# Three-layer compressed interaction network over embeddings, with a top MLP

A Trainium2 kernel in raw Bass, and a series of changes to it. Each change is traced through the code, then its result is given.

The batch of 512 is taken in 16 blocks of 32 samples, each block in four tiles of 128 rows. Pool gathers embedding rows, SP passes them through DRAM into x0t and pairs, and the tensor engine forms layer 0 in ps0 and, per tile, ten groups of layer 1 in the psd and psa banks. The vector engine multiplies and accumulates the "d" groups into slot 0 of parts; the scalar engine scales the "a" groups into prods, which Pool adds into slot 1, and directly into slots 2 and 3. finish_tile sums parts into cur1, the tensor engine turns cur1 and x0d into grams, and after the blocks layer 2 and the MLP reuse the weight and product buffers. Counting semaphores with explicit waits order all of it.

## The inputs

The reference program's inputs, by name, type and shape:

~~~text
dense_ctx: float32 [512, 16]
ids: int32 [512, 39]
tbl_0: float32 [1000, 16]
tbl_1: float32 [125000, 16]
tbl_2: float32 [125000, 16]
tbl_3: float32 [1250, 16]
tbl_4: float32 [12500, 16]
tbl_5: float32 [12500, 16]
tbl_6: float32 [12500, 16]
tbl_7: float32 [1000, 16]
tbl_8: float32 [12500, 16]
tbl_9: float32 [1000, 16]
tbl_10: float32 [1000, 16]
tbl_11: float32 [12500, 16]
tbl_12: float32 [125000, 16]
tbl_13: float32 [1000, 16]
tbl_14: float32 [12500, 16]
tbl_15: float32 [1250, 16]
tbl_16: float32 [125000, 16]
tbl_17: float32 [1250, 16]
tbl_18: float32 [1000, 16]
tbl_19: float32 [1000, 16]
tbl_20: float32 [12500, 16]
tbl_21: float32 [1000, 16]
tbl_22: float32 [1250, 16]
tbl_23: float32 [1250, 16]
tbl_24: float32 [125000, 16]
tbl_25: float32 [1250, 16]
tbl_26: float32 [1000, 16]
tbl_27: float32 [12500, 16]
tbl_28: float32 [1250, 16]
tbl_29: float32 [1000, 16]
tbl_30: float32 [12500, 16]
tbl_31: float32 [1000, 16]
tbl_32: float32 [1250, 16]
tbl_33: float32 [12500, 16]
tbl_34: float32 [125000, 16]
tbl_35: float32 [125000, 16]
tbl_36: float32 [1250, 16]
tbl_37: float32 [1000, 16]
tbl_38: float32 [1250, 16]
W_top1: float32 [400, 512]
b_top1: float32 [512]
W_top2: float32 [512, 256]
b_top2: float32 [256]
W_top3: float32 [256, 1]
L0_rec_f0: float32 [1521, 128]
L0_rec_f1: float32 [4992, 128]
L0_rec_f2: float32 [4992, 128]
~~~

## The kernel

This version passes the check below.

~~~python
from contextlib import ExitStack
import concourse.bass as bass
from concourse import mybir
F32 = mybir.dt.float32
F32R = mybir.dt.float32r
I32 = mybir.dt.int32
ALU = mybir.AluOpType
ACT = mybir.ActivationFunctionType
AX = mybir.AxisListType
B, F, D = 512, 39, 16
M = 128
BB = 32
NBLK = B // BB
COLS = BB * D
TILES = 4
TB = BB // TILES
SHIFTS = (F + 1) // 2
SPT = 3
L0T = -(-SHIFTS // SPT)
ROWS = SPT * F
FPC = 4
CH = -(-F // FPC)
GF = 4
NG = -(-F // GF)
FX = F + 1
PATTERN = ["adaadadaad", "adaadadaad", "adaadadaad", "adaadadaad"]
DIRECT = 2
D_RING, A_RING, P_RING = 2, 3, 4
D_OFF = [sum(p.count("d") for p in PATTERN[:t]) for t in range(TILES + 1)]
A_OFF = [sum(p.count("a") for p in PATTERN[:t]) for t in range(TILES + 1)]
ND, NA = D_OFF[TILES], A_OFF[TILES]
assert ND % D_RING == 0 and NA % A_RING == 0
P_OFF = [A_OFF[t] - DIRECT * t for t in range(TILES + 1)]
NP = P_OFF[TILES]
assert NP % P_RING == 0
ADD_OFF = [P_OFF[t] - t for t in range(TILES + 1)]
NADD = ADD_OFF[TILES]
Z0_AT = {(0, 0): [2], (0, 2): [3], (0, 3): [4], (1, 1): [5], (1, 2): [6]}
L0_AT = {(0, 6): 0, (0, 8): 1, (1, 1): 2, (1, 4): 3, (1, 7): 4, (2, 0): 6, (2, 3): 5}
Z0_AT_FIRST = {(0, 2): [0], (0, 3): [1, 2], (1, 1): [3, 4], (1, 2): [5], (1, 3): [6]}
L0_AT_FIRST = {(1, 2): 0, (1, 4): 1, (1, 6): 2, (1, 9): 3, (2, 1): 4, (2, 2): 6, (2, 4): 5}
WARMING = 3
SPLIT = [2, 3, 4, 5]
ON_POOL = SPLIT[0]
L0_END = 5
NS = len(SPLIT)
ZL_POOL_AT = (0, 1)
ZL_POOL_AT_FIRST = (1, 0)
ZH_AT = {(0, 3): 2, (0, 5): 3, (1, 0): 4, (1, 2): 5}
ZL_AT = {(0, 3): 3, (1, 0): 4, (1, 3): 5}
ZH_AT_FIRST = {(1, 1): 2, (1, 3): 3, (1, 4): 4, (1, 5): 5}
ZL_AT_FIRST = {(1, 2): 3, (1, 3): 4, (2, 0): 5}
assert all(sorted(at.values()) == SPLIT for at in (ZH_AT, ZH_AT_FIRST))
CUR0_AT, SUM_AT = (2, 3), (2, 3)
HIGH_AT = {(2, 4): 0, (3, 0): 1, (3, 2): 2}
SCALARS_AT = {(2, 5): 0, (3, 1): 1, (3, 3): 2}
LOW_AT = {(2, 3): 0, (3, 1): 1, (3, 2): 2}
EARLY_Z0_AT = {(3, 2): 0, (3, 3): 1}
FIRST_PIECES = [(0, 1), (1, 3), (3, 5), (5, L0T)]
GATHERS_AT = [0, 4, 3, 3]
GATHERS_AT_FIRST = [0, 0, 5, 5]
LAST = BB * (F - FPC * (CH - 1))
assert BB * FPC == 128 and SHIFTS % FPC == 0
SCR_DMAS, LOAD_DMAS = 3, 4
W2_EARLY = 28
W2_CHUNK, W2_RING = 7, 3
W2_CHUNKS = [(f, min(f + W2_CHUNK, F)) for f in range(0, F, W2_CHUNK)]
W2_AHEAD = 3
L2_RING = 4
assert W2_EARLY % W2_CHUNK == 0 and W2_RING * W2_CHUNK * M + L2_RING * B <= F * M
def adds_before_free(p):
    t = max(t for t in range(TILES) if P_OFF[t] <= p)
    return ADD_OFF[t] + max(p - P_OFF[t], 1)
def starts(b):
    return isinstance(b, int) and b == 0
def build(nc, tables, ids, w0a, w0b, w1, w2, wt1, bt1, wt2, bt2, wt3, dense, mask, ident, out):
    scratch = nc.dram_tensor("x0_rows", (F + SHIFTS, BB, D), F32, kind="Internal").ap()
    scr_rows = scratch.rearrange("f b d -> f (b d)")
    H1T, H2T = wt1.shape[1] // 128, wt2.shape[1] // 128
    with ExitStack() as ctx:
        def sb(name, shape, dt=F32):
            return ctx.enter_context(nc.sbuf_tensor(name, shape, dt))
        def sem(name):
            return ctx.enter_context(nc.semaphore(name))
        w1h = sb("w1h", [128, F * M], F32R)
        w1l = sb("w1l", [128, F * M], F32R)
        w0s = sb("w0s", [128, L0T, M])
        wt1_sb = sb("wt1_sb", [128, 4, H1T * 128])
        w0h = sb("w0h", [128, NS * M], F32R)
        w0l = sb("w0l", [128, NS * M], F32R)
        wt3_sb = sb("wt3_sb", [128, H2T])
        bt1_sb = sb("bt1_sb", [128, H1T])
        bt2_sb = sb("bt2_sb", [128, H2T])
        mask_sb = sb("mask_sb", [128, TB])
        ident_sb = sb("ident_sb", [128, ROWS])
        ids_sb = sb("ids_sb", [128, (NBLK + 1) * CH], I32)
        base_sb = ids_sb[:, NBLK * CH:(NBLK + 1) * CH]
        idx = sb("idx", [128, CH], I32)
        idx_first = sb("idx_first", [128, 2, CH], I32)
        emb = sb("emb", [128, CH, D])
        emb_first = sb("emb_first", [128, 2, CH, D])
        x0t = sb("x0t", [128, COLS])
        pairs = sb("pairs", [128, L0T, COLS])
        z0h = sb("z0h", [128, NS * COLS], F32R)
        z0l = sb("z0l", [128, NS * COLS], F32R)
        x1f = sb("x1f", [128, COLS])
        x1h = sb("x1h", [128, COLS], F32R)
        x1l = sb("x1l", [128, COLS], F32R)
        x0c = sb("x0c", [128, TILES, FX])
        prods = sb("prods", [128, P_RING, GF * M])
        parts = sb("parts", [128, 2, 2 + DIRECT, GF * M])
        cur1 = sb("cur1", [128, 2, M])
        x0d = sb("x0d", [128, 2, TB, FX])
        gram = sb("gram", [128, FX, B])
        s0 = sb("s0", [128, B])
        graw = gram[:, :, :].rearrange("p f b -> p (f b)")
        w1raw = graw[:, 0:F * M]
        w0braw = graw[:, F * M:F * M + L0T * M].rearrange("p (t m) -> p t m", m=M)
        w2early = pairs[:, :, :].rearrange("p t n -> p (t n)")
        w2late = prods[:, :, :].rearrange("p k n -> p (k n)")[:, 0:(F - W2_EARLY) * M]
        h1 = prods[:, 0:H1T, :]
        h2 = parts[:, 0, 0:H2T, :]
        wt2_sb = parts[:, 1, 0:H1T * H2T * 128 // B, :].rearrange("p a n -> p (a n)").rearrange("p (k n) -> p k n", k=H1T)
        dense_sb = x0t[0:16, :]
        s2 = x1f
        y_sb = s0[0:1, :]
        def lanes(w, j):
            at = 2 * M * (j // 2) + j % 2
            return w[:, at:at + 2 * M - 1:2]
        def w2_slot(w, i):
            at = M * W2_CHUNK * (i % W2_RING)
            return w[:, at:at + M * (W2_CHUNKS[i][1] - W2_CHUNKS[i][0])]
        def gram_slot(w, f):
            at = M * W2_CHUNK * W2_RING + B * (f % L2_RING)
            return w[:, at:at + B]
        def w2_part(a, b):
            if b <= W2_EARLY:
                return w2early[:, M * a:M * b]
            return w2late[:, M * (a - W2_EARLY):M * (b - W2_EARLY)]
        psd = [ctx.enter_context(nc.psum_tensor(f"psd{i}", [128, 512], F32)) for i in range(D_RING)]
        psa = [ctx.enter_context(nc.psum_tensor(f"psa{i}", [128, 512], F32)) for i in range(A_RING)]
        ps0 = ctx.enter_context(nc.psum_tensor("ps0", [128, 512], F32))
        pst = ctx.enter_context(nc.psum_tensor("pst", [128, 512], F32))
        psg = ctx.enter_context(nc.psum_tensor("psg", [128, 512], F32))
        ids_in, w0_in, w1_in, const_in, mlp_in, wt2_in, w2a_in, w2b_in = (
            sem(n) for n in ("ids_in", "w0_in", "w1_in", "const_in", "mlp_in", "wt2_in", "w2a_in", "w2b_in"))
        w0_summed = sem("w0_summed")
        w1h_ready = sem("w1h_ready")
        w1l_ready = sem("w1l_ready")
        ones_ready = sem("ones_ready")
        idx_ready = sem("idx_ready")
        gathered_first = [sem(f"gathered_first{i}") for i in range(2)]
        gathered = sem("gathered")
        scr_written = sem("scr_written")
        loaded = sem("loaded")
        loaded_first = [sem(f"loaded_first{i}") for i in range(len(FIRST_PIECES) - 1)]
        z0_ready = sem("z0_ready")
        w0h_ready = sem("w0h_ready")
        w0l_ready = sem("w0l_ready")
        z0h_ready = sem("z0h_ready")
        z0l_ready = sem("z0l_ready")
        z0l_pool = sem("z0l_pool")
        l0_done = sem("l0_done")
        tr_done = sem("tr_done")
        x1f_ready = sem("x1f_ready")
        x1h_ready = sem("x1h_ready")
        x1l_ready = sem("x1l_ready")
        x0c_ready = sem("x0c_ready")
        y_d = sem("y_d")
        y_a = sem("y_a")
        acc_steps = sem("acc_steps")
        act_prods = sem("act_prods")
        pool_adds = sem("pool_adds")
        c1_ready = sem("c1_ready")
        x0d_ready = sem("x0d_ready")
        g2_done = sem("g2_done")
        g2_copied = sem("g2_copied")
        w2h_ready = sem("w2h_ready")
        w2l_pool = sem("w2l_pool")
        gh_ready = sem("gh_ready")
        gl_dve = sem("gl_dve")
        l2_steps = sem("l2_steps")
        s2_ready = sem("s2_ready")
        h1_done = sem("h1_done")
        h1_ready = sem("h1_ready")
        h2_done = sem("h2_done")
        h2_ready = sem("h2_ready")
        y_done = sem("y_done")
        y_ready = sem("y_ready")
        stored = sem("stored")
        block = ctx.enter_context(nc.Block())
        @block.sync
        def _(sp):
            def rows_at(row, parts, n):
                return bass.AP(scr_rows.tensor, row * COLS, [[D, parts], [FPC * COLS, n], [1, D]])
            def rows_to_dram(b):
                src = emb
                if starts(b):
                    src = emb_first[:, 0, :, :]
                    sp.wait_ge(gathered_first[0], 16 * CH)
                elif isinstance(b, int) and b == 1:
                    src = emb_first[:, 1, :, :]
                    sp.wait_ge(gathered_first[1], 16 * CH)
                    sp.wait_ge(loaded, 16 * LOAD_DMAS)
                    for done in loaded_first:
                        sp.wait_ge(done, 16 * SPT)
                else:
                    sp.wait_ge(gathered, 16 * CH * (b - 1))
                    sp.wait_ge(loaded, 16 * LOAD_DMAS * b)
                sp.dma_start(rows_at(0, 128, CH - 1), src[:, 0:CH - 1, :]).then_inc(scr_written, 16)
                sp.dma_start(rows_at(FPC * (CH - 1), LAST, 1), src[0:LAST, CH - 1:CH, :]).then_inc(scr_written, 16)
                sp.dma_start(rows_at(F, 128, SHIFTS // FPC), src[:, 0:SHIFTS // FPC, :]).then_inc(scr_written, 16)
            def load_rows(b):
                sp.wait_ge(scr_written, 16 * SCR_DMAS * (b + 1))
                sp.wait_ge(l0_done, b)
                sp.wait_ge(tr_done, b)
                src = bass.AP(scr_rows.tensor, 0, [[0, SPT], [COLS, F], [1, COLS]])
                sp.dma_start(x0t[0:ROWS, :], src).then_inc(loaded, 16)
                for k in range(SPT):
                    n = len(range(k, SHIFTS, SPT))
                    src = bass.AP(scr_rows.tensor, k * COLS, [[COLS, F], [SPT * COLS, n], [1, COLS]])
                    sp.dma_start(pairs[F * k:F * k + F, 0:n, :], src).then_inc(loaded, 16)
            def load_first_rows():
                sp.wait_ge(scr_written, 16 * SCR_DMAS)
                src = bass.AP(scr_rows.tensor, 0, [[0, SPT], [COLS, F], [1, COLS]])
                sp.dma_start(x0t[0:ROWS, :], src).then_inc(loaded, 16)
                for (first, end), done in zip(FIRST_PIECES, [loaded, *loaded_first]):
                    for k in range(SPT):
                        n = min(end, len(range(k, SHIFTS, SPT))) - first
                        src = bass.AP(scr_rows.tensor, (k + SPT * first) * COLS, [[COLS, F], [SPT * COLS, n], [1, COLS]])
                        sp.dma_start(pairs[F * k:F * k + F, first:first + n, :], src).then_inc(done, 16)
            sp.dma_start(ids_sb[:, :], ids).then_inc(ids_in, 16)
            sp.dma_start(w0s[0:ROWS, :, :], w0a).then_inc(w0_in, 16)
            sp.dma_start(w0braw[F:ROWS, 0, :], w0b[F:ROWS, 0, :]).then_inc(w0_in, 16)
            sp.dma_start(w0braw[0:ROWS, 1:L0T, :], w0b[:, 1:L0T, :]).then_inc(w0_in, 16)
            sp.dma_start(w1raw.rearrange("g (f m) -> g f m", m=M), w1.rearrange("(f g) m -> g f m", g=128)).then_inc(w1_in, 16)
            rows_to_dram(0)
            load_first_rows()
            rows_to_dram(1)
            load_rows(1)
            rows_to_dram(2)
            load_rows(2)
            with sp.Fori(1, NBLK - 2) as b:
                rows_to_dram(b + 2)
                load_rows(b + 2)
            w2v = w2.rearrange("(f g) m -> g f m", g=128)
            sp.dma_start(wt1_sb[:, 0:3, :], wt1[0:384, :].rearrange("(k p) n -> p k n", p=128)).then_inc(mlp_in, 16)
            sp.dma_start(wt1_sb[0:16, 3, :], wt1[384:400, :]).then_inc(mlp_in, 16)
            sp.wait_ge(l0_done, NBLK)
            sp.dma_start(w2early.rearrange("g (f m) -> g f m", m=M), w2v[:, 0:W2_EARLY, :]).then_inc(w2a_in, 16)
            sp.wait_ge(tr_done, NBLK)
            sp.dma_start(dense_sb, dense).then_inc(mlp_in, 16)
            sp.wait_ge(pool_adds, NBLK * NADD)
            sp.dma_start(w2late.rearrange("g (f m) -> g f m", m=M), w2v[:, W2_EARLY:F, :]).then_inc(w2b_in, 16)
            sp.wait_ge(c1_ready, NBLK * TILES)
            sp.dma_start(wt2_sb, wt2.rearrange("(k p) n -> p k n", p=128)).then_inc(wt2_in, 16)
            sp.wait_ge(y_ready, 1)
            sp.dma_start(out.rearrange("b o -> o b"), y_sb[:, :]).then_inc(stored, 16)
            sp.wait_ge(stored, 16)
        @block.gpsimd
        def _(pool):
            def row_numbers(b, at):
                pool.wait_ge(scr_written, 16 * SCR_DMAS * b)
                pool.tensor_tensor(idx[:, :], ids_sb[:, at], base_sb, ALU.add).then_inc(idx_ready, 1)
            def gather(c):
                n = BB * min(FPC, F - FPC * c)
                pool.indirect_dma_start(emb[0:n, c, :], None, tables,
                                        bass.IndirectOffsetOnAxis(idx[0:n, c:c + 1], 0)).then_inc(gathered, 16)
            def block_of(b, ahead, gather_ahead, at=None):
                c = 0
                gathers = GATHERS_AT_FIRST if starts(b) else GATHERS_AT
                first_tile = min(t for t in range(TILES) if gathers[t])
                for t in range(TILES):
                    T = b * TILES + t
                    n_adds = ADD_OFF[t + 1] - ADD_OFF[t]
                    for k in range(max(n_adds, gathers[t])):
                        if gather_ahead and t == first_tile - 1 and k == n_adds - 1:
                            row_numbers(b + 3, at)
                        if k == 1:
                            pool.wait_ge(x0c_ready, T + 1)
                            if t >= 2 or not starts(b):
                                pool.wait_ge(g2_done, T - 1)
                            pool.tensor_tensor(x0d[:, t % 2, :, :],
                                               x0c[:, t, :].unsqueeze(1).to_broadcast([128, TB, FX]),
                                               mask_sb[:, :].unsqueeze(2).to_broadcast([128, TB, FX]),
                                               ALU.mult).then_inc(x0d_ready, 1)
                        if k < n_adds:
                            p = P_OFF[t] + k + 1
                            if k == 0:
                                if t >= 2 or not starts(b):
                                    pool.wait_ge(c1_ready, T - 1)
                            else:
                                pool.wait_ge(pool_adds, b * NADD + ADD_OFF[t] + k)
                            pool.wait_ge(act_prods, b * NA + A_OFF[t] + k + 2)
                            first = prods[:, (p - 1) % P_RING, :] if k == 0 else parts[:, t % 2, 1, :]
                            if gather_ahead and t == first_tile and k == 0:
                                pool.wait_ge(idx_ready, b + 4)
                            pool.tensor_tensor(parts[:, t % 2, 1, :], first, prods[:, p % P_RING, :],
                                               ALU.add).then_inc(pool_adds, 1)
                        if ahead and (t, k) == (ZL_POOL_AT_FIRST if starts(b) else ZL_POOL_AT):
                            pool.wait_ge(z0h_ready, b * NS + 1)
                            pool.tensor_tensor(z0l[0:ROWS, 0:COLS], pairs[0:ROWS, ON_POOL, :],
                                               z0h[0:ROWS, 0:COLS].bitcast(F32), ALU.subtract).then_inc(z0l_pool, 1)
                        if gather_ahead and k < gathers[t]:
                            gather(c)
                            c += 1
            pool.wait_ge(ids_in, 16)
            for b in range(2):
                pool.tensor_tensor(idx_first[:, b, :], ids_sb[:, b * CH:b * CH + CH], base_sb, ALU.add).then_inc(idx_ready, 1)
                pool.wait_ge(idx_ready, b + 1)
                for c in range(CH):
                    n = BB * min(FPC, F - FPC * c)
                    pool.indirect_dma_start(emb_first[0:n, b, c, :], None, tables,
                                            bass.IndirectOffsetOnAxis(idx_first[0:n, b, c:c + 1], 0)
                                            ).then_inc(gathered_first[b], 16)
            pool.tensor_tensor(idx[:, :], ids_sb[:, 2 * CH:3 * CH], base_sb, ALU.add).then_inc(idx_ready, 1)
            pool.memset(x0c[:, :, F:FX], 1.0).then_inc(ones_ready, 1)
            pool.wait_ge(idx_ready, 3)
            for c in range(CH):
                gather(c)
            pool.wait_ge(ones_ready, 1)
            pool.wait_ge(const_in, 16 * 5)
            block_of(0, True, True, slice(3 * CH, 4 * CH))
            with pool.Fori(1, NBLK - 3) as b:
                block_of(b, True, True, bass.ds((b + 3) * CH, CH))
            block_of(NBLK - 3, True, False)
            block_of(NBLK - 2, True, False)
            block_of(NBLK - 1, False, False)
            for i in range(len(W2_CHUNKS)):
                pool.wait_ge(w2h_ready, i + 1)
                if i >= W2_RING:
                    pool.wait_ge(l2_steps, W2_CHUNKS[i - W2_RING][1])
                pool.tensor_tensor(w2_slot(w1l, i), w2_part(*W2_CHUNKS[i]), w2_slot(w1h, i).bitcast(F32),
                                   ALU.subtract).then_inc(w2l_pool, 1)
        @block.vector
        def _(dve):
            def z0(b, k):
                if k == 0:
                    dve.wait_ge(loaded, 16 * LOAD_DMAS * (b + 1))
                if starts(b):
                    for (first, end), done in zip(FIRST_PIECES[1:], loaded_first):
                        if k == first:
                            dve.wait_ge(done, 16 * SPT)
                rows = F * len(range(SPT * k, min(SPT * k + SPT, SHIFTS)))
                dve.tensor_tensor(pairs[0:rows, k, :], x0t[0:rows, :], pairs[0:rows, k, :], ALU.mult).then_inc(z0_ready, 1)
            def pair_low_part(b, k):
                i = SPLIT.index(k)
                dve.wait_ge(z0h_ready, (b - 1) * NS + i + 1)
                c = slice(COLS * i, COLS * i + COLS)
                dve.tensor_tensor(z0l[0:ROWS, c], pairs[0:ROWS, k, :], z0h[0:ROWS, c].bitcast(F32),
                                  ALU.subtract).then_inc(z0l_ready, 1)
            def low_part(b, t):
                dve.wait_ge(x1h_ready, b * TILES + t + 1)
                c = slice(128 * t, 128 * t + 128)
                dve.tensor_tensor(x1l[:, c], x1f[:, c], x1h[:, c].bitcast(F32), ALU.subtract).then_inc(x1l_ready, 1)
            def sum_cur0(b, at):
                dve.wait_ge(x1f_ready, b + 1)
                dve.tensor_reduce(s0[:, at], x1f[:, :].rearrange("p (b d) -> p b d", d=D), AX.X, ALU.add)
            def finish_tile(T, t):
                if not isinstance(T, int) or T >= 2:
                    dve.wait_ge(g2_done, T - 1)
                dve.tensor_reduce(cur1[:, t % 2, :],
                                  parts[:, t % 2, :, :].rearrange("p k (j m i) -> p m (k j) i", m=M, i=2),
                                  AX.XY, ALU.add).then_inc(c1_ready, 1)
            def block_of(b, ahead, ahead2, at=None):
                for t in range(TILES):
                    T = b * TILES + t
                    groups = [g for g in range(NG) if PATTERN[t][g] == "d"]
                    for n, g in enumerate(groups):
                        d = D_OFF[t] + n
                        y = psd[d % D_RING]
                        G = b * ND + d
                        dve.wait_ge(y_d, G + 1)
                        if n == 0:
                            dve.wait_ge(x0c_ready, T + 1)
                            dve.tensor_tensor(parts[:, t % 2, 0, :].rearrange("p (j m i) -> p j i m", m=M, i=2),
                                              y[:, :].rearrange("p (j i m) -> p j i m", m=M, i=2),
                                              x0c[:, t, GF * g:GF * g + GF].rearrange("p (j i) -> p j i", i=2)
                                              .unsqueeze(3).to_broadcast([128, GF // 2, 2, M]),
                                              ALU.mult).then_inc(acc_steps, 2)
                        else:
                            nf = min(GF, F - GF * g)
                            for j in range(nf):
                                if j == 0:
                                    dve.wait_ge(acc_steps, 2 * G - 1)
                                if j == 2:
                                    dve.wait_ge(acc_steps, 2 * G)
                                acc = lanes(parts[:, t % 2, 0, :], j)
                                op = dve.scalar_tensor_tensor(acc, y[:, M * j:M * j + M],
                                                              x0c[:, t, GF * g + j:GF * g + j + 1], acc,
                                                              ALU.mult, ALU.add)
                                if j in (1, nf - 1):
                                    op.then_inc(acc_steps, 1)
                        if n == 0:
                            tp = (t - 1) % TILES
                            bp = b if t else b - 1
                            if t or not starts(b):
                                dve.wait_ge(act_prods, bp * NA + A_OFF[tp + 1])
                                dve.wait_ge(pool_adds, bp * NADD + ADD_OFF[tp + 1])
                                dve.wait_ge(acc_steps, 2 * (bp * ND + D_OFF[tp + 1]))
                                finish_tile(T - 1, tp)
                        if t == 1 and n == 3:
                            low_part(b, TILES - 1)
                        z0_at = Z0_AT_FIRST if starts(b) else Z0_AT
                        if ahead:
                            for k in z0_at.get((t, n), []):
                                z0(b + 1, k)
                            zl_at = ZL_AT_FIRST if starts(b) else ZL_AT
                            if (t, n) in zl_at:
                                pair_low_part(b + 1, zl_at[t, n])
                        if ahead and (t, n) == SUM_AT:
                            sum_cur0(b + 1, at)
                        if ahead and (t, n) in LOW_AT:
                            low_part(b + 1, LOW_AT[t, n])
                        if ahead2 and (t, n) in EARLY_Z0_AT:
                            z0(b + 2, EARLY_Z0_AT[t, n])
            dve.memset(w0braw[0:F, 0, :], 0.0).then_inc(w0_summed, 1)
            dve.wait_ge(w0_summed, 1)
            dve.wait_ge(w0_in, 48)
            dve.tensor_tensor(w0s[0:ROWS, :, :], w0s[0:ROWS, :, :], w0braw[0:ROWS, :, :], ALU.add).then_inc(w0_summed, 1)
            split_w0 = w0s[0:ROWS, SPLIT[0]:SPLIT[-1] + 1, :].rearrange("p t m -> p (t m)")
            dve.wait_ge(w0h_ready, 1)
            dve.tensor_tensor(w0l[0:ROWS, :], split_w0, w0h[0:ROWS, :].bitcast(F32), ALU.subtract).then_inc(w0l_ready, 1)
            third = F * M // 3
            for k in range(3):
                c = slice(k * third, (k + 1) * third)
                dve.wait_ge(w1h_ready, k + 1)
                dve.tensor_tensor(w1l[:, c], w1raw[:, c], w1h[:, c].bitcast(F32), ALU.subtract).then_inc(w1l_ready, 1)
            for k in range(L0T):
                z0(0, k)
            for t in range(3):
                low_part(0, t)
            sum_cur0(0, slice(0, BB))
            block_of(0, True, True, slice(BB, 2 * BB))
            with dve.Fori(1, NBLK - 2) as b:
                block_of(b, True, True, bass.ds((b + 1) * BB, BB))
            block_of(NBLK - 2, True, False, slice((NBLK - 1) * BB, NBLK * BB))
            block_of(NBLK - 1, False, False)
            dve.wait_ge(act_prods, NBLK * NA)
            dve.wait_ge(pool_adds, NBLK * NADD)
            dve.wait_ge(acc_steps, 2 * NBLK * ND)
            finish_tile(NBLK * TILES - 1, TILES - 1)
            for f in range(F):
                dve.wait_ge(gh_ready, f + 1)
                if f >= L2_RING:
                    dve.wait_ge(l2_steps, f - L2_RING + 1)
                dve.tensor_tensor(gram_slot(w1l, f), gram[:, f, :], gram_slot(w1h, f).bitcast(F32),
                                  ALU.subtract).then_inc(gl_dve, 1)
        @block.scalar
        def _(act):
            def load_cur0(b):
                act.wait_ge(l0_done, b + 1)
                if not starts(b):
                    act.wait_ge(x1l_ready, b * TILES)
                act.activation(x1f[:, :], ps0[:, :], ACT.Copy).then_inc(x1f_ready, 1)
                act.wait_ge(x1f_ready, b + 1)
            def pair_high_part(b, k):
                i = SPLIT.index(k)
                act.wait_ge(z0_ready, b * L0T + k + 1)
                act.wait_ge(l0_done, b)
                c = slice(COLS * i, COLS * i + COLS)
                act.activation(z0h[0:ROWS, c], pairs[0:ROWS, k, :], ACT.Copy).then_inc(z0h_ready, 1)
            def high_part(b, t):
                c = slice(128 * t, 128 * t + 128)
                if not starts(b):
                    act.wait_ge(y_d, (b - 1) * ND + D_OFF[t + 1])
                act.activation(x1h[:, c], x1f[:, c], ACT.Copy).then_inc(x1h_ready, 1)
            def scalars(b, t):
                act.wait_ge(tr_done, b + 1)
                if not starts(b):
                    act.wait_ge(acc_steps, 2 * ((b - 1) * ND + D_OFF[t + 1]))
                    act.wait_ge(x0d_ready, (b - 1) * TILES + t + 1)
                act.activation(x0c[:, t, 0:F], pst[:, ROWS * t:ROWS * t + F], ACT.Copy).then_inc(x0c_ready, 1)
            def gram_out(T, at):
                act.wait_ge(g2_done, T + 1)
                act.activation(gram[:, :, at], psg[:, 0:TB * FX].rearrange("p (b f) -> p f b", f=FX),
                               ACT.Copy).then_inc(g2_copied, 1)
            def block_of(b, ahead):
                for t in range(TILES):
                    T = b * TILES + t
                    groups = [g for g in range(NG) if PATTERN[t][g] == "a"]
                    for n, g in enumerate(groups):
                        a = A_OFF[t] + n
                        y = psa[a % A_RING]
                        act.wait_ge(y_a, b * NA + a + 1)
                        if n == 0:
                            act.wait_ge(x0c_ready, T + 1)
                        if n < len(groups) - DIRECT:
                            p = P_OFF[t] + n
                            dst = prods[:, p % P_RING, :]
                            if p >= P_RING:
                                act.wait_ge(pool_adds, b * NADD + adds_before_free(p - P_RING))
                            elif not starts(b):
                                act.wait_ge(pool_adds, (b - 1) * NADD + adds_before_free(p - P_RING + NP))
                        else:
                            dst = parts[:, t % 2, 2 + n - (len(groups) - DIRECT), :]
                            if t >= 2 or not starts(b):
                                act.wait_ge(c1_ready, T - 1)
                        for j in range(GF):
                            op = act.activation(lanes(dst, j), y[:, M * j:M * j + M], ACT.Copy,
                                                scale=x0c[:, t, GF * g + j:GF * g + j + 1])
                        op.then_inc(act_prods, 1)
                        if n == 1 and (t >= 2 or not starts(b)):
                            at = (slice((T - 2) * TB, (T - 1) * TB) if isinstance(T, int)
                                  else bass.ds((T - 2) * TB, TB))
                            gram_out(T - 2, at)
                        zh_at = ZH_AT_FIRST if starts(b) else ZH_AT
                        if ahead and (t, n) in zh_at:
                            pair_high_part(b + 1, zh_at[t, n])
                        if t == 0 and n == 0:
                            high_part(b, 3)
                        if t == 0 and n == 2:
                            scalars(b, 3)
                        if ahead:
                            if (t, n) == CUR0_AT:
                                load_cur0(b + 1)
                            if (t, n) in HIGH_AT:
                                high_part(b + 1, HIGH_AT[t, n])
                            if (t, n) in SCALARS_AT:
                                scalars(b + 1, SCALARS_AT[t, n])
            act.dma_start(ident_sb[0:ROWS, :], ident).then_inc(const_in, 16)
            act.dma_start(mask_sb[:, :], mask).then_inc(const_in, 16)
            act.dma_start(bt1_sb[:, :], bt1).then_inc(const_in, 16)
            act.dma_start(bt2_sb[:, :], bt2).then_inc(const_in, 16)
            act.dma_start(wt3_sb[:, :], wt3).then_inc(const_in, 16)
            split_w0 = w0s[0:ROWS, SPLIT[0]:SPLIT[-1] + 1, :].rearrange("p t m -> p (t m)")
            act.wait_ge(w0_summed, 2)
            act.activation(w0h[0:ROWS, :], split_w0, ACT.Copy).then_inc(w0h_ready, 1)
            act.wait_ge(w1_in, 16)
            third = F * M // 3
            for k in range(3):
                c = slice(k * third, (k + 1) * third)
                act.activation(w1h[:, c], w1raw[:, c], ACT.Copy).then_inc(w1h_ready, 1)
            load_cur0(0)
            for t in range(3):
                high_part(0, t)
            act.wait_ge(w1l_ready, 3)
            for t in range(3):
                scalars(0, t)
            block_of(0, True)
            with act.Fori(1, NBLK - 2) as b:
                block_of(b, True)
            block_of(NBLK - 2, True)
            block_of(NBLK - 1, False)
            def w2_high(i):
                if i >= W2_RING:
                    act.wait_ge(l2_steps, W2_CHUNKS[i - W2_RING][1])
                if W2_CHUNKS[i][0] == W2_EARLY:
                    act.wait_ge(w2b_in, 16)
                act.activation(w2_slot(w1h, i), w2_part(*W2_CHUNKS[i]), ACT.Copy).then_inc(w2h_ready, 1)
            act.wait_ge(y_a, NBLK * NA)
            act.wait_ge(y_d, NBLK * ND)
            act.wait_ge(w2a_in, 16)
            w2_high(0)
            for T in range(NBLK * TILES - 2, NBLK * TILES):
                gram_out(T, slice(T * TB, (T + 1) * TB))
                if T == NBLK * TILES - 2:
                    w2_high(1)
            act.wait_ge(g2_copied, NBLK * TILES)
            for f in range(F):
                for i in range(2, len(W2_CHUNKS)):
                    if f == W2_CHUNKS[i - 1][0] - W2_AHEAD:
                        w2_high(i)
                if f >= L2_RING:
                    act.wait_ge(l2_steps, f - L2_RING + 1)
                act.activation(gram_slot(w1h, f), gram[:, f, :], ACT.Copy).then_inc(gh_ready, 1)
            act.wait_ge(l2_steps, F)
            act.activation(s2[:, :], psg[:, :], ACT.Copy).then_inc(s2_ready, 1)
            act.wait_ge(const_in, 16 * 5)
            act.wait_ge(pool_adds, NBLK * NADD)
            for m, y in enumerate([ps0, pst, psa[0], psa[1]][:H1T]):
                act.wait_ge(h1_done, m + 1)
                act.activation(h1[:, m, :], y[:, :], ACT.Relu, bias=bt1_sb[:, m:m + 1]).then_inc(h1_ready, 1)
            for m in range(H2T):
                act.wait_ge(h2_done, m + 1)
                act.activation(h2[:, m, :], psd[m][:, :], ACT.Relu, bias=bt2_sb[:, m:m + 1]).then_inc(h2_ready, 1)
            act.wait_ge(y_done, 1)
            act.activation(y_sb[:, :], psg[0:1, :], ACT.Copy).then_inc(y_ready, 1)
        @block.tensor
        def _(pe):
            def layer0(b, k):
                if k == 0 and not starts(b):
                    pe.wait_ge(x1f_ready, b)
                pe.wait_ge(z0_ready, b * L0T + k + 1)
                if k in SPLIT and not starts(b):
                    i = SPLIT.index(k)
                    pe.wait_ge(z0h_ready, (b - 1) * NS + i + 1)
                    if k == ON_POOL:
                        pe.wait_ge(z0l_pool, b)
                    else:
                        pe.wait_ge(z0l_ready, (b - 1) * (NS - 1) + i)
                    c = slice(COLS * i, COLS * i + COLS)
                    w = slice(M * i, M * i + M)
                    pe.matmul(ps0[:, :], w0h[0:ROWS, w], z0h[0:ROWS, c], start=False, stop=False)
                    pe.matmul(ps0[:, :], w0h[0:ROWS, w], z0l[0:ROWS, c], start=False, stop=False)
                    op = pe.matmul(ps0[:, :], w0l[0:ROWS, w], z0h[0:ROWS, c], start=False, stop=(k == L0_END))
                    if k == L0_END:
                        op.then_inc(l0_done, 1)
                    return
                rows = F * len(range(SPT * k, min(SPT * k + SPT, SHIFTS)))
                op = pe.matmul(ps0[:, :], w0s[0:rows, k, :], pairs[0:rows, k, :], start=(k == 0), stop=(k == L0_END))
                if k == L0_END:
                    op.then_inc(l0_done, 1)
            def turn_x0(b):
                pe.wait_ge(loaded, 16 * LOAD_DMAS * (b + 1))
                if not starts(b):
                    pe.wait_ge(x0c_ready, b * TILES)
                for t in range(TILES):
                    op = pe.transpose(pst[:, ROWS * t:ROWS * t + ROWS], x0t[0:ROWS, 128 * t:128 * t + 128], ident_sb[0:ROWS, :])
                op.then_inc(tr_done, 1)
            def grams(T, t):
                pe.wait_ge(c1_ready, T + 1)
                pe.wait_ge(x0d_ready, T + 1)
                if not isinstance(T, int) or T > 0:
                    pe.wait_ge(g2_copied, T)
                pe.matmul(psg[:, 0:TB * FX], cur1[:, t % 2, :], x0d[:, t % 2, :, :].rearrange("p b f -> p (b f)"),
                          start=True, stop=True).then_inc(g2_done, 1)
            def block_of(b, ahead):
                for t in range(TILES):
                    T = b * TILES + t
                    d, a = D_OFF[t], A_OFF[t]
                    hi, lo = x1h[:, 128 * t:128 * t + 128], x1l[:, 128 * t:128 * t + 128]
                    pe.wait_ge(x1h_ready, T + 1)
                    for g in range(NG):
                        n = M * min(GF, F - GF * g)
                        c = slice(GF * M * g, GF * M * g + n)
                        if PATTERN[t][g] == "d":
                            y, full = psd[d % D_RING], y_d
                            if d >= D_RING or not starts(b):
                                pe.wait_ge(acc_steps, 2 * (b * ND + d - D_RING + 1))
                            d += 1
                        else:
                            y, full = psa[a % A_RING], y_a
                            if a >= A_RING or not starts(b):
                                pe.wait_ge(act_prods, b * NA + a - A_RING + 1)
                            a += 1
                        pe.matmul(y[:, 0:n], hi, w1h[:, c], start=True, stop=False)
                        pe.matmul(y[:, 0:n], hi, w1l[:, c], start=False, stop=False)
                        if g == 0:
                            pe.wait_ge(x1l_ready, T + 1)
                        pe.matmul(y[:, 0:n], lo, w1h[:, c], start=False, stop=True).then_inc(full, 1)
                        if ahead:
                            l0_at = L0_AT_FIRST if starts(b) else L0_AT
                            if (t, g) in l0_at:
                                layer0(b + 1, l0_at[t, g])
                            if t == 1 and g == 5:
                                turn_x0(b + 1)
                        if g == NG - 1 and (t or not starts(b)):
                            grams(T - 1, (t - 1) % TILES)
            pe.wait_ge(w0_summed, 2)
            pe.wait_ge(scr_written, 16 * SCR_DMAS)
            for _ in range(WARMING):
                pe.matmul(ps0[:, :], w0s[0:ROWS, 0, :], w0s[0:ROWS, 0:4, :].rearrange("p t m -> p (t m)"), start=True, stop=True)
            pe.wait_ge(const_in, 16 * 5)
            turn_x0(0)
            for k in [*(k for k in range(L0T) if k != L0_END), L0_END]:
                layer0(0, k)
            pe.wait_ge(w1h_ready, 3)
            pe.wait_ge(w1l_ready, 3)
            pe.wait_ge(w0l_ready, 1)
            block_of(0, True)
            with pe.Fori(1, NBLK - 2) as b:
                block_of(b, True)
            block_of(NBLK - 2, True)
            block_of(NBLK - 1, False)
            pe.wait_ge(mlp_in, 16 * 3)
            pe.wait_ge(x1f_ready, NBLK)
            pe.wait_ge(x0c_ready, NBLK * TILES)
            banks = [ps0, pst, psa[0], psa[1]][:H1T]
            for m, y in enumerate(banks):
                c = slice(128 * m, 128 * m + 128)
                if m == 2:
                    grams(NBLK * TILES - 1, TILES - 1)
                    pe.wait_ge(act_prods, NBLK * NA)
                pe.matmul(y[:, :], wt1_sb[:, 0, c], s0[:, :], start=True, stop=False)
                pe.matmul(y[:, :], wt1_sb[0:16, 3, c], dense_sb, start=False, stop=False)
            pe.wait_ge(g2_copied, NBLK * TILES)
            for f in range(F):
                i = f // W2_CHUNK
                if f == W2_CHUNKS[i][0]:
                    pe.wait_ge(w2h_ready, i + 1)
                    pe.wait_ge(w2l_pool, i + 1)
                m = slice(M * (f % W2_CHUNK), M * (f % W2_CHUNK) + M)
                w_high, w_low = w2_slot(w1h, i)[:, m], w2_slot(w1l, i)[:, m]
                pe.wait_ge(gh_ready, f + 1)
                pe.matmul(psg[:, :], w_high, gram_slot(w1h, f), start=(f == 0), stop=False)
                pe.matmul(psg[:, :], w_low, gram_slot(w1h, f), start=False, stop=False)
                pe.wait_ge(gl_dve, f + 1)
                op = pe.matmul(psg[:, :], w_high, gram_slot(w1l, f), start=False, stop=(f == F - 1))
                op.then_inc(l2_steps, 1)
            for m, y in enumerate(banks):
                c = slice(128 * m, 128 * m + 128)
                pe.matmul(y[:, :], wt1_sb[:, 1, c], gram[:, F, :], start=False, stop=False)
            pe.wait_ge(s2_ready, 1)
            for m, y in enumerate(banks):
                c = slice(128 * m, 128 * m + 128)
                pe.matmul(y[:, :], wt1_sb[:, 2, c], s2[:, :], start=False, stop=True).then_inc(h1_done, 1)
            pe.wait_ge(wt2_in, 16)
            for k in range(H1T):
                pe.wait_ge(h1_ready, k + 1)
                for m in range(H2T):
                    op = pe.matmul(psd[m][:, :], wt2_sb[:, k, 128 * m:128 * m + 128], h1[:, k, :],
                                   start=(k == 0), stop=(k == H1T - 1))
                    if k == H1T - 1:
                        op.then_inc(h2_done, 1)
            for k in range(H2T):
                pe.wait_ge(h2_ready, k + 1)
                op = pe.matmul(psg[0:1, :], wt3_sb[:, k:k + 1], h2[:, k, :], start=(k == 0), stop=(k == H2T - 1))
            op.then_inc(y_done, 1)
def kernel(**inputs):
    import numpy as np
    import concourse.bacc as bacc
    from concourse.bass_utils import run_bass_kernel_spmd
    nc = bacc.Bacc("TRN2", target_bir_lowering=False, num_devices=1)
    arr = {k: np.asarray(v) for k, v in inputs.items()}
    tabs = [arr[f"tbl_{f}"] for f in range(F)]
    start = np.concatenate([[0], np.cumsum([t.shape[0] for t in tabs])])[:F]
    ids = np.concatenate([arr["ids"], arr["ids"][:, 0:CH * FPC - F]], axis=1)
    ids = ids.reshape(NBLK, BB, CH, FPC).transpose(3, 1, 0, 2).reshape(128, NBLK * CH)
    first_row = np.zeros(CH * FPC, np.int32)
    first_row[:F] = start
    base = np.repeat(first_row.reshape(CH, FPC).T, BB, axis=0)
    f_of = np.arange(SPT * L0T * F).reshape(SPT * L0T, F) % F
    g_of = (f_of + np.arange(SPT * L0T)[:, None]) % F
    w0 = arr["L0_rec_f0"]
    def by_tile(rows):
        return np.ascontiguousarray(w0[rows.reshape(-1)].reshape(L0T, ROWS, M).transpose(1, 0, 2))
    samples = np.arange(128)[:, None] // D == np.arange(TB)[None, :]
    arrays = {
        "tables": np.concatenate(tabs, axis=0),
        "ids_and_first_rows": np.ascontiguousarray(np.concatenate([ids, base], axis=1).astype(np.int32)),
        "w0_pairs": by_tile(f_of * F + g_of),
        "w0_mirrored": by_tile(g_of * F + f_of),
        "w1": arr["L0_rec_f1"],
        "w2": arr["L0_rec_f2"],
        "w_top1": arr["W_top1"],
        "b_top1": np.ascontiguousarray(arr["b_top1"].reshape(-1, 128).T),
        "w_top2": arr["W_top2"],
        "b_top2": np.ascontiguousarray(arr["b_top2"].reshape(-1, 128).T),
        "w_top3": np.ascontiguousarray(arr["W_top3"].reshape(-1, 128).T),
        "dense": np.ascontiguousarray(arr["dense_ctx"].T),
        "sample_mask": samples.astype(np.float32),
        "identity": np.eye(ROWS, dtype=np.float32),
    }
    args = [nc.dram_tensor(k, v.shape, mybir.dt.from_np(v.dtype), kind="ExternalInput").ap() for k, v in arrays.items()]
    out = nc.dram_tensor("out_0", (B, 1), F32, kind="ExternalOutput").ap()
    build(nc, *args, out)
    result = run_bass_kernel_spmd(nc, [arrays], core_ids=[0])
    return result.results[0]["out_0"]
~~~

## The check

Each version is built for the chip and then run in the instruction-level simulator with its race detector on. The run must end, and the outputs must be finite and agree with the reference within bounds. A version can fail by a data race (a PSUM bank conflict among them), a semaphore race, a deadlock, NaN or inf, wrong values, a read of memory that it has not written, or a refusal by the build. The simulator fills memory that was never written with NaN and refuses most reads of bytes that still belong to an earlier tile.

## Change 1, to the kernel above

~~~diff
--- before.py
+++ after.py
@@ -68,6 +68,10 @@
 W2_AHEAD = 3
 L2_RING = 4
 assert W2_EARLY % W2_CHUNK == 0 and W2_RING * W2_CHUNK * M + L2_RING * B <= F * M
+def on_pool(f):
+    return f % 4 == 3
+def turn(f, pool):
+    return sum(on_pool(i) == pool for i in range(f + 1))
 def adds_before_free(p):
     t = max(t for t in range(TILES) if P_OFF[t] <= p)
     return ADD_OFF[t] + max(p - P_OFF[t], 1)
@@ -177,7 +181,9 @@
         g2_copied = sem("g2_copied")
         w2h_ready = sem("w2h_ready")
         w2l_pool = sem("w2l_pool")
+        w2l_dve = sem("w2l_dve")
         gh_ready = sem("gh_ready")
+        gl_pool = sem("gl_pool")
         gl_dve = sem("gl_dve")
         l2_steps = sem("l2_steps")
         s2_ready = sem("s2_ready")
@@ -326,12 +332,16 @@
             block_of(NBLK - 3, True, False)
             block_of(NBLK - 2, True, False)
             block_of(NBLK - 1, False, False)
-            for i in range(len(W2_CHUNKS)):
-                pool.wait_ge(w2h_ready, i + 1)
-                if i >= W2_RING:
-                    pool.wait_ge(l2_steps, W2_CHUNKS[i - W2_RING][1])
-                pool.tensor_tensor(w2_slot(w1l, i), w2_part(*W2_CHUNKS[i]), w2_slot(w1h, i).bitcast(F32),
-                                   ALU.subtract).then_inc(w2l_pool, 1)
+            pool.wait_ge(w2h_ready, 1)
+            pool.tensor_tensor(w2_slot(w1l, 0), w2_part(*W2_CHUNKS[0]), w2_slot(w1h, 0).bitcast(F32),
+                               ALU.subtract).then_inc(w2l_pool, 1)
+            for f in range(F):
+                if on_pool(f):
+                    pool.wait_ge(gh_ready, f + 1)
+                    if f >= L2_RING:
+                        pool.wait_ge(l2_steps, f - L2_RING + 1)
+                    pool.tensor_tensor(gram_slot(w1l, f), gram[:, f, :], gram_slot(w1h, f).bitcast(F32),
+                                       ALU.subtract).then_inc(gl_pool, 1)
         @block.vector
         def _(dve):
             def z0(b, k):
@@ -441,11 +451,19 @@
             dve.wait_ge(acc_steps, 2 * NBLK * ND)
             finish_tile(NBLK * TILES - 1, TILES - 1)
             for f in range(F):
-                dve.wait_ge(gh_ready, f + 1)
-                if f >= L2_RING:
-                    dve.wait_ge(l2_steps, f - L2_RING + 1)
-                dve.tensor_tensor(gram_slot(w1l, f), gram[:, f, :], gram_slot(w1h, f).bitcast(F32),
-                                  ALU.subtract).then_inc(gl_dve, 1)
+                for i in range(1, len(W2_CHUNKS)):
+                    if f == (W2_CHUNKS[i - 1][0] - W2_AHEAD if i > 1 else 0):
+                        dve.wait_ge(w2h_ready, i + 1)
+                        if i >= W2_RING:
+                            dve.wait_ge(l2_steps, W2_CHUNKS[i - W2_RING][1])
+                        dve.tensor_tensor(w2_slot(w1l, i), w2_part(*W2_CHUNKS[i]), w2_slot(w1h, i).bitcast(F32),
+                                          ALU.subtract).then_inc(w2l_dve, 1)
+                if not on_pool(f):
+                    dve.wait_ge(gh_ready, f + 1)
+                    if f >= L2_RING:
+                        dve.wait_ge(l2_steps, f - L2_RING + 1)
+                    dve.tensor_tensor(gram_slot(w1l, f), gram[:, f, :], gram_slot(w1h, f).bitcast(F32),
+                                      ALU.subtract).then_inc(gl_dve, 1)
         @block.scalar
         def _(act):
             def load_cur0(b):
@@ -679,13 +697,19 @@
                 i = f // W2_CHUNK
                 if f == W2_CHUNKS[i][0]:
                     pe.wait_ge(w2h_ready, i + 1)
-                    pe.wait_ge(w2l_pool, i + 1)
+                    if i == 0:
+                        pe.wait_ge(w2l_pool, 1)
+                    else:
+                        pe.wait_ge(w2l_dve, i)
                 m = slice(M * (f % W2_CHUNK), M * (f % W2_CHUNK) + M)
                 w_high, w_low = w2_slot(w1h, i)[:, m], w2_slot(w1l, i)[:, m]
                 pe.wait_ge(gh_ready, f + 1)
                 pe.matmul(psg[:, :], w_high, gram_slot(w1h, f), start=(f == 0), stop=False)
                 pe.matmul(psg[:, :], w_low, gram_slot(w1h, f), start=False, stop=False)
-                pe.wait_ge(gl_dve, f + 1)
+                if on_pool(f):
+                    pe.wait_ge(gl_pool, turn(f, True))
+                else:
+                    pe.wait_ge(gl_dve, turn(f, False))
                 op = pe.matmul(psg[:, :], w_high, gram_slot(w1l, f), start=False, stop=(f == F - 1))
                 op.then_inc(l2_steps, 1)
             for m, y in enumerate(banks):
~~~

The low parts of W2 chunks 1 onward move from Pool to the vector engine, and every fourth gram's low part moves the other way, with new semaphores w2l_dve and gl_pool. Two things are to be checked: whether each w2h_ready and l2_steps wait in the vector engine's new order can be met without later work of its own, and whether turn matches the increments of gl_pool and gl_dve.

W2_CHUNKS holds six chunks, (0, 7) to (35, 39). The vector loop takes chunks 1 to 5 at f = 0, 4, 11, 18 and 25. The scalar engine calls w2_high(1) ahead of its gram loop, and w2_high for chunks 2 to 5 at f = 4, 11, 18 and 25, before that f's copy. Chunks 3, 4 and 5 wait for l2_steps of 7, 14 and 21, which need the tensor engine through f = 6, 13 and 20. Those steps use low parts up to the same f and chunks up to 0, 1 and 2. Those on the vector engine stand earlier in its order, whose own f = 10, 17 and 24 already waited for those counts, and Pool's need nothing later of it. Every wait is met.

on_pool is true for f = 3, 7, ..., 35, nine values; thirty remain. Each engine increments once per f of its own, ascending, and turn counts them inclusively: turn(3, True) is 1, turn(38, False) is 30. Each wait therefore covers its own f. Slot 3 of the low grams' ring belongs to Pool alone, and w2l_dve reaches i with chunk i, as `pe.wait_ge(w2l_dve, i)` asks.

Verdict: it passes the check.

Result: the version passed the check.

## Change 2, to the kernel above

~~~diff
--- before.py
+++ after.py
@@ -385,7 +385,7 @@
                                     dve.wait_ge(acc_steps, 2 * G - 1)
                                 if j == 2:
                                     dve.wait_ge(acc_steps, 2 * G)
-                                acc = lanes(parts[:, t % 2, 0, :], j)
+                                acc = parts[:, t % 2, 0, M * j:M * j + M]
                                 op = dve.scalar_tensor_tensor(acc, y[:, M * j:M * j + M],
                                                               x0c[:, t, GF * g + j:GF * g + j + 1], acc,
                                                               ALU.mult, ALU.add)
~~~

The accumulator slice acc of scalar_tensor_tensor becomes the consecutive columns M * j to M * j + M of parts instead of the slice from lanes. Two things are to be checked: whether the acc_steps waits at j == 0 and j == 2 cover the columns each accumulation reads, and whether acc holds the same column order as the first tensor_tensor product and the view that finish_tile reduces.

The new acc takes columns 0 to 127 for j = 0, 128 to 255 for j = 1, and 256 to 511 for j = 2 and 3. The wait at j == 0 asks for acc_steps 2 * G - 1, which the preceding group reaches after its j == 1, and the wait at j == 2 asks for 2 * G, reached at that group's end. A first product adds 2 once all 512 columns are written. The lower and upper halves are therefore covered, and no access is unordered.

The first product writes through `"p (j m i) -> p j i m"` with i=2, so map m of lane 2 * J + i lies at column 256 * J + 2 * m + i. finish_tile folds columns 256 * J + 2 * m and the one after it into map m. The new acc for j = 0 adds map m at column m: map 5's term lands at column 5 and is summed into map 2. This misplaces groups 4, 6 and 9 of every tile, 11 of the 39 fields, so cur1, the grams and the output are wrong.

Verdict: it gives wrong values.

Result: the version gave wrong values.

~~~text
output 0 (512, 1): relative error 9.393e-01 (under 2e-2 is asked for); farthest at (509, 0): -9.82012939453125 for 3.4735212326049805
~~~

## Change 3, to the kernel above

~~~diff
--- before.py
+++ after.py
@@ -497,7 +497,7 @@
                             if t >= 2 or not starts(b):
                                 act.wait_ge(c1_ready, T - 1)
                         for j in range(GF):
-                            op = act.activation(lanes(dst, j), y[:, M * j:M * j + M], ACT.Copy,
+                            op = act.activation(dst[:, M * j:M * j + M], y[:, M * j:M * j + M], ACT.Copy,
                                                 scale=x0c[:, t, GF * g + j:GF * g + j + 1])
                         op.then_inc(act_prods, 1)
                         if n == 1 and (t >= 2 or not starts(b)):
~~~

The scalar engine's scaled copies now write consecutive runs of M columns of dst in place of the slices from lanes. Two things are to be checked: whether the column order of prods and parts written here is the one finish_tile reduces, and whether the four copies fill all GF * M columns of dst before act_prods is incremented.

Each copy now puts map m of lane j at column M * j + m of dst. For the first four "a" groups of a tile dst is a prods buffer, which Pool adds column by column into slot 1 of parts; for the last two it is slot 2 or 3. finish_tile still views parts as `"p k (j m i) -> p m (k j) i"` with i=2, folding columns 256 * J + 2 * m and 256 * J + 2 * m + 1 into map m. Lane 0's map 7 at column 7 is thus summed into map 3, and lane 1's map 0 at column 128 into map 64. Slot 0, whose writers are unchanged, is in the folded order; slots 1, 2 and 3 are not.

The four copies cover columns 0 to 511 once each, and the last carries act_prods. The Trainium skill, page "PSUM — Partial Sum Buffer", calls the ScalarE queue strict FIFO, so the increment means a full dst. Ordering holds, yet six groups per tile, 24 of 39 fields, enter cur1 under wrong maps, and the output is wrong.

Verdict: it gives wrong values.

Result: the version gave wrong values.

~~~text
output 0 (512, 1): relative error 1.210e+00 (under 2e-2 is asked for); farthest at (391, 0): 7.49472713470459 for -3.9377663135528564
~~~

## Change 4, on top of change 1

~~~diff
--- before.py
+++ after.py
@@ -128,9 +128,6 @@
         dense_sb = x0t[0:16, :]
         s2 = x1f
         y_sb = s0[0:1, :]
-        def lanes(w, j):
-            at = 2 * M * (j // 2) + j % 2
-            return w[:, at:at + 2 * M - 1:2]
         def w2_slot(w, i):
             at = M * W2_CHUNK * (i % W2_RING)
             return w[:, at:at + M * (W2_CHUNKS[i][1] - W2_CHUNKS[i][0])]
@@ -395,7 +392,7 @@
                                     dve.wait_ge(acc_steps, 2 * G - 1)
                                 if j == 2:
                                     dve.wait_ge(acc_steps, 2 * G)
-                                acc = lanes(parts[:, t % 2, 0, :], j)
+                                acc = parts[:, t % 2, 0, M * j:M * j + M]
                                 op = dve.scalar_tensor_tensor(acc, y[:, M * j:M * j + M],
                                                               x0c[:, t, GF * g + j:GF * g + j + 1], acc,
                                                               ALU.mult, ALU.add)
@@ -515,7 +512,7 @@
                             if t >= 2 or not starts(b):
                                 act.wait_ge(c1_ready, T - 1)
                         for j in range(GF):
-                            op = act.activation(lanes(dst, j), y[:, M * j:M * j + M], ACT.Copy,
+                            op = act.activation(dst[:, M * j:M * j + M], y[:, M * j:M * j + M], ACT.Copy,
                                                 scale=x0c[:, t, GF * g + j:GF * g + j + 1])
                         op.then_inc(act_prods, 1)
                         if n == 1 and (t >= 2 or not starts(b)):
~~~

The helper lanes is removed, and its two callers, the vector engine's acc and the scalar engine's scaled copies, index consecutive runs of M columns instead. Two things are to be checked: whether the order these callers write in parts agrees with the first tensor_tensor product and with finish_tile, and whether the acc_steps waits cover the columns that each scalar_tensor_tensor reads.

Two writers of parts change: acc in slot 0 and the scalar copies, which feed slots 1, 2 and 3. Both now put map m of lane j at column M * j + m. Two other lines keep the pairwise order of the version it starts from. The first product goes through `"p (j m i) -> p j i m"`, which puts map m of lane 2 * J + i at column 256 * J + 2 * m + i, and finish_tile's `"p k (j m i) -> p m (k j) i"` folds columns 256 * J + 2 * m and the next into map m. Map 9 of lane 0, written at column 9 by a copy or an accumulation, is summed into map 4. Only group 1 of each tile, 4 of 39 fields, arrives with every map in place, so cur1 and the output are wrong.

The acc_steps counts still match. The wait for 2 * G - 1 covers columns 0 to 255, used by j = 0 and 1, and the wait for 2 * G covers 256 to 511. No access is unordered; the fault is in the values alone.

Verdict: it gives wrong values.

Result: the version gave wrong values.

~~~text
output 0 (512, 1): relative error 1.397e+00 (under 2e-2 is asked for); farthest at (175, 0): 2.3350107669830322 for -10.566535949707031
~~~

## Change 5, to the kernel above

~~~diff
--- before.py
+++ after.py
@@ -373,10 +373,9 @@
                         dve.wait_ge(y_d, G + 1)
                         if n == 0:
                             dve.wait_ge(x0c_ready, T + 1)
-                            dve.tensor_tensor(parts[:, t % 2, 0, :].rearrange("p (j m i) -> p j i m", m=M, i=2),
-                                              y[:, :].rearrange("p (j i m) -> p j i m", m=M, i=2),
-                                              x0c[:, t, GF * g:GF * g + GF].rearrange("p (j i) -> p j i", i=2)
-                                              .unsqueeze(3).to_broadcast([128, GF // 2, 2, M]),
+                            dve.tensor_tensor(parts[:, t % 2, 0, :].rearrange("p (j m) -> p j m", m=M),
+                                              y[:, :].rearrange("p (j m) -> p j m", m=M),
+                                              x0c[:, t, GF * g:GF * g + GF].unsqueeze(2).to_broadcast([128, GF, M]),
                                               ALU.mult).then_inc(acc_steps, 2)
                         else:
                             nf = min(GF, F - GF * g)
@@ -385,7 +384,7 @@
                                     dve.wait_ge(acc_steps, 2 * G - 1)
                                 if j == 2:
                                     dve.wait_ge(acc_steps, 2 * G)
-                                acc = lanes(parts[:, t % 2, 0, :], j)
+                                acc = parts[:, t % 2, 0, M * j:M * j + M]
                                 op = dve.scalar_tensor_tensor(acc, y[:, M * j:M * j + M],
                                                               x0c[:, t, GF * g + j:GF * g + j + 1], acc,
                                                               ALU.mult, ALU.add)
@@ -399,7 +398,7 @@
                                 dve.wait_ge(pool_adds, bp * NADD + ADD_OFF[tp + 1])
                                 dve.wait_ge(acc_steps, 2 * (bp * ND + D_OFF[tp + 1]))
                                 finish_tile(T - 1, tp)
-                        if t == 1 and n == 3:
+                        if t == 0 and n == 0:
                             low_part(b, TILES - 1)
                         z0_at = Z0_AT_FIRST if starts(b) else Z0_AT
                         if ahead:
~~~

The vector engine's first product and acc use consecutive runs of M columns of parts, and low_part for the last tile moves to t == 0, n == 0. Two things are to be checked: whether the x1h_ready count low_part awaits there can be reached without later vector work, and whether all slots of parts share the column order that finish_tile reduces.

low_part(b, 3) waits for x1h_ready b * TILES + 4, which high_part(b, 3) supplies under the scalar engine's own `if t == 0 and n == 0:`. Ahead of that call stand waits for y_a b * NA + 1, from the block's first group, and for x0c_ready, pool_adds and y_d counts of earlier work. The first group itself needs x1l_ready T + 1, given by low_part(b, 0) beforehand. None of this needs vector work behind the moved call, so the count arrives. The columns of x1l rewritten were last read by the previous block's matmuls; by the Trainium skill, page "TensorE: Matmul & The Clock Gate", these complete in program order, before the y_d count already awaited.

Slot 0 now holds map m of lane j at column M * j + m, from the first product and acc alike. The scalar copies still use lanes, so slots 1, 2 and 3 hold pairs. finish_tile folds columns 256 * J + 2 * m and the next into map m for all four slots. Slot 0's map 3 of lane 0, at column 3, goes to map 1. Four groups per tile, 15 of 39 fields, are summed under wrong maps, and the output is wrong.

Verdict: it gives wrong values.

Result: the version gave wrong values.

~~~text
output 0 (512, 1): relative error 1.023e+00 (under 2e-2 is asked for); farthest at (509, 0): -9.747478485107422 for 3.4735212326049805
~~~
